# Start-up of the second convolution on the tensor engine: product order for the first image's leading row blocks, and the count of warm-up matmuls

A Trainium2 kernel in raw Bass, reviewed for correctness before it was run.

## The reference

~~~python
import numpy as np
import jax
import jax.numpy as jnp
def _softmax(x, axis=-1):
    return jax.nn.softmax(x, axis=axis)
def _gelu(x):
    return jax.nn.gelu(x, approximate=True)
def _silu(x):
    return jax.nn.silu(x)
def _sigmoid(x):
    return jax.nn.sigmoid(x)
def _layernorm(x, axis=-1, eps=1e-5):
    m = jnp.mean(x, axis=axis, keepdims=True)
    v = jnp.var(x, axis=axis, keepdims=True)
    return (x - m) / jnp.sqrt(v + eps)
def _scatter_add(tgt, idx, src, axis=0):
    return tgt.at[idx].add(src)
def _segment_sum(src, seg, n):
    return jax.ops.segment_sum(src, seg, n)
kernel_name = 'mk_conv_preact_d2_conv_nchw32_6c2059'
def setup_inputs(seed: int = 0):
    np.random.seed(seed)
    _w = jnp.asarray
    def _rec_inputs():
        import jax
        import jax.numpy as jnp
        _gk = jax.random.key(seed)
        x = -0.0002928 + 1 * jax.random.normal(jax.random.fold_in(_gk, 1), (8, 32, 128, 128), jnp.float32)
        return x
    x = _rec_inputs()
    def _L0_conv_setup():
        import jax, jax.numpy as jnp
        import numpy as np
        key = jax.random.key(seed)
        k1, k2, k3 = jax.random.split(key, 3)
        x = jax.random.normal(k1, (8, 32, 128, 128), dtype=jnp.float32)
        weight = jax.random.normal(k2, (32, 32, 3, 3), dtype=jnp.float32)
        bias = jax.random.normal(k3, (32,), dtype=jnp.float32)
        return {'x': x, 'weight': weight, 'bias': bias, 'stride': 1, 'padding': 1}
    _L0_conv_all = _L0_conv_setup()
    _L0_conv_in = {k: v for k, v in _L0_conv_all.items() if k in ('weight', 'bias', )}
    del _L0_conv_all
    def _L1_conv_setup():
        import jax, jax.numpy as jnp
        import numpy as np
        B, C_IN, H, W = (16, 32, 256, 256)
        C_OUT, KH, KW = (32, 3, 3)
        STRIDE = (1, 1)
        PADDING = (1, 1)
        key = jax.random.key(seed)
        kx, kw = jax.random.split(key)
        x = jax.random.normal(kx, (B, C_IN, H, W), dtype=jnp.float32)
        fan_in = C_IN * KH * KW
        bound = float(np.sqrt(6.0 / fan_in))
        weight = jax.random.uniform(kw, (C_OUT, C_IN, KH, KW), dtype=jnp.float32, minval=-bound, maxval=bound)
        bias = jnp.zeros((C_OUT,), dtype=jnp.float32)
        return {'x': x, 'weight': weight, 'bias': bias}
    _L1_conv_all = _L1_conv_setup()
    _L1_conv_in = {k: v for k, v in _L1_conv_all.items() if k in ('weight', 'bias', )}
    del _L1_conv_all
    return {
        "x": x,
        "L0_conv_weight": _L0_conv_in["weight"],
        "L0_conv_bias": _L0_conv_in["bias"],
        "L1_conv_weight": _L1_conv_in["weight"],
        "L1_conv_bias": _L1_conv_in["bias"],
    }
def reference(x, L0_conv_weight, L0_conv_bias, L1_conv_weight, L1_conv_bias):
    import jax
    import jax.numpy as jnp
    def _L0_conv_ref(x, weight, bias, stride, padding):
        import jax, jax.numpy as jnp
        import numpy as np
        B, C, H, W = x.shape
        O, _, K, _ = weight.shape
        fft_H = 2 ** int(np.ceil(np.log2(H + K - 1)))
        fft_W = 2 ** int(np.ceil(np.log2(W + K - 1)))
        px = jnp.pad(x, ((0, 0), (0, 0), (0, fft_H - H), (0, fft_W - W)))
        fx = jnp.fft.fft2(px, norm='ortho')
        pw = jnp.pad(weight, ((0, 0), (0, 0), (0, fft_H - K), (0, fft_W - K)))
        wf = jnp.fft.fft2(pw, norm='ortho')
        fout = jnp.einsum('bihw,oihw->bohw', fx, wf)
        sp = jnp.fft.ifft2(fout, norm='ortho').real
        out_h = (H + 2 * padding - K) // stride + 1
        out_w = (W + 2 * padding - K) // stride + 1
        sh = (fft_H - out_h) // 2
        sw = (fft_W - out_w) // 2
        out = sp[:, :, sh:sh + out_h, sw:sw + out_w]
        return out + bias[None, :, None, None]
    def _L1_conv_ref(x, weight, bias):
        import jax, jax.numpy as jnp
        import numpy as np
        B, C_IN, H, W = (16, 32, 256, 256)
        C_OUT, KH, KW = (32, 3, 3)
        STRIDE = (1, 1)
        PADDING = (1, 1)
        out = jax.lax.conv_general_dilated(x, weight, window_strides=STRIDE, padding=[(PADDING[0], PADDING[0]), (PADDING[1], PADDING[1])], dimension_numbers=('NCHW', 'OIHW', 'NCHW'))
        return out + bias[None, :, None, None]
    def _gn(v, G=16, eps=1e-5):
        B_, C_, H_, W_ = v.shape
        g = v.reshape(B_, G, C_ // G, H_, W_)
        m = jnp.mean(g, axis=(2, 3, 4), keepdims=True)
        s = jnp.var(g, axis=(2, 3, 4), keepdims=True)
        return ((g - m) / jnp.sqrt(s + eps)).reshape(v.shape)
    def _ln_c(v, eps=1e-6):
        m = jnp.mean(v, axis=1, keepdims=True)
        s = jnp.var(v, axis=1, keepdims=True)
        return (v - m) / jnp.sqrt(s + eps)
    def _ln_t(v, eps=1e-5):
        m = jnp.mean(v, axis=-1, keepdims=True)
        s = jnp.var(v, axis=-1, keepdims=True)
        return (v - m) / jnp.sqrt(s + eps)
    def _to_tokens(v):
        B_, C_, H_, W_ = v.shape
        return v.reshape(B_, C_, H_ * W_).transpose(0, 2, 1)
    def _from_tokens(t, like):
        B_, C_, H_, W_ = like.shape
        return t.transpose(0, 2, 1).reshape(B_, C_, H_, W_)
    x = x + _L0_conv_ref(_gn(x), L0_conv_weight, L0_conv_bias, 1, 1)
    x = x + _L1_conv_ref(_gn(x), L1_conv_weight, L1_conv_bias)
    return x
_drawn_inputs = setup_inputs
def setup_inputs(seed=0):
    import zlib
    import numpy as np
    out = dict(_drawn_inputs(seed))
    spreads = {'L1_conv_bias': (0.0, 0.1)}
    factors = {}
    for name, (base, spread) in spreads.items():
        noise = np.random.default_rng([zlib.crc32(name.encode()), seed]).standard_normal(out[name].shape)
        drawn = base * np.exp(spread * noise) if base else spread * noise
        out[name] = jnp.asarray(drawn.astype(out[name].dtype))
    for name, factor in factors.items():
        out[name] = (out[name] * factor).astype(out[name].dtype)
    return out
~~~

## The kernel before

This version passed the check below.

~~~python
from contextlib import ExitStack
import concourse.bass as bass
from concourse import mybir
F32 = mybir.dt.float32
F32R = mybir.dt.float32r
ALU = mybir.AluOpType
ACT = mybir.ActivationFunctionType
P = 128
SIDE = 65
CELLS = SIDE * SIDE
OUT = 64
VALID = OUT * OUT
REG = 34
SRC = SIDE - REG
EPS = 1e-5
FFT_SCALE = 1.0 / 256.0
PAD_K = CELLS / VALID
L0_ROWS = [(0, 12), (12, 11), (23, 11)]
L1_ROWS = 8
CH1 = OUT // L1_ROWS
HD_ROWS = [(0, 9)] + [(9 + 8 * k, 8) for k in range(7)]
PIECES = [(0, 12), (12, 34), (34, 48), (48, SIDE)]
STATS = [(0, 12, 0, REG, 0), (12, 11, 0, REG, 1), (23, 11, 0, REG, 1),
         (0, 12, REG, SIDE - REG, 0), (12, 11, REG, SIDE - REG, 1), (23, 11, REG, SIDE - REG, 1),
         (34, 7, 0, SIDE, 2), (41, 7, 0, SIDE, 2), (48, 6, 0, SIDE, 3), (54, 6, 0, SIDE, 3), (60, 5, 0, SIDE, 3)]
ORDER = sorted(range(len(STATS)), key=lambda k: STATS[k][4])
N0 = len(L0_ROWS)
EARLY = 5
EARLY2 = 6
FIRST_AT = 1
ROOT_AT = 6
SUMS_AT = 4
CONSTS0, CONSTS1 = 4, 2
WARM = (32, 12, 14, 14)
PRODUCTS = ("hh", "hl", "lh")
def conv_blocks(nc, x, w0, w1, ident, g, bias0, bias1, out):
    images = x.shape[0]
    with ExitStack() as ctx:
        def sb(name, shape, dt=F32):
            return ctx.enter_context(nc.sbuf_tensor(name, shape, dt))
        def ps(name, shape):
            return ctx.enter_context(nc.psum_tensor(name, shape, F32))
        def sem(name):
            return ctx.enter_context(nc.semaphore(name))
        xs = [sb(f"x_{p}", [P, SIDE, SIDE]) for p in range(2)]
        hi1 = [sb(f"hi1_{p}", [P, SIDE, SIDE], F32R) for p in range(2)]
        lo1 = [sb(f"lo1_{p}", [P, SIDE, SIDE], F32R) for p in range(2)]
        hl0 = sb("hl0", [P, 2, REG + 1, REG + 1], F32R)
        w0_base, w1_base = sb("w0_base", [P, 512]), sb("w1_base", [P, 512])
        identity = sb("identity", [P, 512])
        w_scaled = sb("w_scaled", [P, 512])
        w0_hi, w0_lo = sb("w0_hi", [P, 512], F32R), sb("w0_lo", [P, 512], F32R)
        w1_hi = [sb(f"w1_hi_{p}", [P, 512], F32R) for p in range(2)]
        w1_lo = [sb(f"w1_lo_{p}", [P, 512], F32R) for p in range(2)]
        group = sb("group", [P, P])
        b0, b1 = sb("b0", [P, 1]), sb("b1", [P, 1])
        b0_2, b0_sq = sb("b0_2", [P, 1]), sb("b0_sq", [P, 1])
        bn = [sb(f"bn_{p}", [P, len(STATS), 6]) for p in range(2)]
        mv = sb("mv", [P, 2])
        mom = sb("mom", [P, 4])
        tmp = sb("tmp", [P, 8])
        neg_mean0 = sb("neg_mean0", [P, 1])
        neg_mean1 = [sb(f"neg_mean1_{p}", [P, 1]) for p in range(2)]
        out_bias = [sb(f"out_bias_{p}", [P, 1]) for p in range(2)]
        var, std, rstd = sb("var", [P, 2]), sb("std", [P, 2]), sb("rstd", [P, 2])
        zeros = sb("zeros", [P, 512], mybir.dt.bfloat16)
        stage = sb("stage", [P, CH1 // 2, 2 * 512])
        ps1 = ps("ps1", [P, 4, 512])
        ps0 = ps("ps0", [P, N0, 512])
        psg = ps("psg", [P, 4])
        consts0_in, consts1_in = sem("consts0_in"), sem("consts1_in")
        zeros_ready = sem("zeros_ready")
        x_in = [[sem(f"x_in_{p}_{q}") for q in range(len(PIECES))] for p in range(2)]
        dve_done = sem("dve_done")
        moments, sums = sem("moments"), sem("sums")
        var_ready, std_ready = sem("var_ready"), sem("std_ready")
        mean1 = sem("mean1")
        hi0_ready, operands0, w1_ready = sem("hi0_ready"), sem("operands0"), sem("w1_ready")
        conv0 = sem("conv0")
        hd1_ready, lo1_ready = sem("hd1_ready"), sem("lo1_ready")
        conv1, evicted = sem("conv1"), sem("evicted")
        stored = [sem(f"stored_{k}") for k in range(CH1 // 2)]
        block = ctx.enter_context(nc.Block())
        loops = (images - 2) // 2
        def sums_at(j, par):
            return SUMS_AT + int(isinstance(j, int) and 2 * j + par == 0)
        @block.sync
        def _(sp):
            def load(j, par, behind=False, pieces=range(len(PIECES))):
                for q in pieces:
                    r0, r1 = PIECES[q]
                    if behind:
                        split = 1 + min(k for k, (first, rows) in enumerate(HD_ROWS) if first + rows >= r1)
                        sp.wait_ge(lo1_ready, CH1 * (2 * j + par - 2) + split)
                    sp.dma_start(xs[par][:, r0:r1, :].rearrange("p y x -> p (y x)"),
                                 x[2 * j + par, :, r0 * SIDE:r1 * SIDE]).then_inc(x_in[par][q], 16)
            def store(j, par, k, c0, c1):
                sp.wait_ge(evicted, CH1 * (2 * j + par) + 2 * k + c1)
                sp.dma_start(out[2 * j + par, :, (2 * k + c0) * 512:(2 * k + c1) * 512],
                             stage[:, k, c0 * 512:c1 * 512]).then_inc(stored[k], 16)
            load(0, 0)
            for dst, src in ((group, g), (b0, bias0), (b1, bias1), (w0_base, w0)):
                sp.dma_start(dst[:], src).then_inc(consts0_in, 16)
            load(0, 1)
            for dst, src in ((w1_base, w1), (identity, ident)):
                sp.dma_start(dst[:], src).then_inc(consts1_in, 16)
            load(1, 0, behind=True)
            def step(j, par, ahead, last=False):
                for k in range(CH1 // 2 - 1):
                    store(j, par, k, 0, 2)
                if ahead:
                    load(j + 1 + par, 1 - par, behind=True, pieces=[0])
                if last:
                    store(j, par, CH1 // 2 - 1, 0, 1)
                    store(j, par, CH1 // 2 - 1, 1, 2)
                else:
                    store(j, par, CH1 // 2 - 1, 0, 2)
                if ahead:
                    load(j + 1 + par, 1 - par, behind=True, pieces=range(1, len(PIECES)))
            with sp.Fori(0, loops - 1) as j:
                step(j, 0, True)
                step(j, 1, True)
            step(loops - 1, 0, True)
            step(loops - 1, 1, False)
            step(loops, 0, False)
            step(loops, 1, False, last=True)
            for k in range(CH1 // 2):
                sp.wait_ge(stored[k], 16 * (images + int(k == CH1 // 2 - 1)))
        @block.vector
        def _(dve):
            SETUP, SOURCE, SUMMED, CHAIN = 3, 4, 9, 11
            CHAIN_OF = {(True, True): CHAIN, (True, False): CHAIN - 2, (False, True): CHAIN - 2}
            count = {"base": 0, "n": 0}
            def begin(base):
                count.update(base=base, n=0)
            def done(ins):
                count["n"] += 1
                ins.then_inc(dve_done, 1)
            def settle():
                dve.wait_ge(dve_done, count["base"] + count["n"])
            def end(steps):
                assert count["n"] == steps, (count, steps)
            def aggregate(par):
                settle()
                nc.vector.memset(tmp[:, 0:1], 0.0)
                done(nc.vector.bn_aggr(mv[:], bn[par][:].rearrange("p k s -> p (k s)")))
                settle()
            def source_stats(j, par, which):
                X = xs[par]
                seen = -1
                for k in which:
                    r0, rows, c0, cols, piece = STATS[k]
                    if piece > seen:
                        dve.wait_ge(x_in[par][piece], 16 * (j + 1))
                        seen = piece
                    stats = nc.vector.bn_stats(bn[par][:, k, :], X[:, r0:r0 + rows, c0:c0 + cols])
                return stats
            def source_moments(j, par, base, which=ORDER):
                begin(base)
                done(source_stats(j, par, which))
                aggregate(par)
                done(nc.vector.tensor_scalar(mom[:, 0:1], mv[:, 0:1], PAD_K, None, ALU.mult))
                done(nc.vector.scalar_tensor_tensor(tmp[:, 0:1], mv[:, 0:1], mv[:, 0:1], mv[:, 1:2], ALU.mult, ALU.add))
                settle()
                nc.vector.tensor_scalar(mom[:, 2:3], tmp[:, 0:1], PAD_K, None, ALU.mult).then_inc(moments, 1)
                end(SOURCE)
            def summed_moments(j, par, base, last=False):
                begin(base)
                n = 2 * j + par
                X = xs[par]
                for k, (r0, rows) in enumerate(L0_ROWS):
                    dve.wait_ge(conv0, N0 * n + k + 1)
                    area = X[:, r0:r0 + rows, 0:REG]
                    done(nc.vector.tensor_tensor(area, area, ps0[:, k, 0:rows * REG].rearrange("p (y x) -> p y x", x=REG),
                                                 ALU.add))
                settle()
                nc.vector.memset(X[0:64, 0:1, 0:REG], 0.0)
                nc.vector.memset(X[0:32, 1:REG, 0:1], 0.0)
                done(nc.vector.memset(X[64:96, 0:REG, 0:1], 0.0))
                settle()
                for k, (r0, rows) in enumerate(L0_ROWS):
                    stats = nc.vector.bn_stats(bn[par][:, k, :], X[:, r0:r0 + rows, 0:REG])
                done(stats)
                aggregate(par)
                done(nc.vector.tensor_scalar(mom[:, 1:2], mv[:, 0:1], PAD_K, b0[:, 0:1], ALU.mult, ALU.add))
                done(nc.vector.scalar_tensor_tensor(tmp[:, 0:1], mv[:, 0:1], mv[:, 0:1], mv[:, 1:2], ALU.mult, ALU.add))
                settle()
                done(nc.vector.tensor_scalar(tmp[:, 1:2], mom[:, 1:2], b0_2[:, 0:1], b0_sq[:, 0:1], ALU.mult,
                                             ALU.subtract))
                settle()
                square = nc.vector.scalar_tensor_tensor(mom[:, 3:4], tmp[:, 0:1], PAD_K, tmp[:, 1:2], ALU.mult, ALU.add)
                if last:
                    square.then_inc(moments, 1)
                end(SUMMED)
            def pad(par, first, end):
                X = xs[par]
                edges = ((0, 64, X[0:64, 0, :]), (64, 128, X[64:128, SIDE - 1, :]),
                         (0, 32, X[0:32, 1:SIDE, 0]), (64, 96, X[64:96, 0:SIDE - 1, 0]),
                         (32, 64, X[32:64, 1:SIDE, SIDE - 1]), (96, 128, X[96:128, 0:SIDE - 1, SIDE - 1]))
                for p0, p1, edge in edges[first:end]:
                    mean = neg_mean1[par][p0:p1, 0:1].broadcast_to([p1 - p0, edge.shape[1]])
                    fill = nc.vector.tensor_scalar(edge, mean, -1.0, None, ALU.mult)
                return fill
            def chain(s, one, zero, base):
                begin(base)
                if one:
                    j1, par = one
                    n1 = 2 * j1 + par
                if zero:
                    j0, par0 = zero
                    n0 = 2 * j0 + par0
                dve.wait_ge(sums, s + 1)
                if one:
                    wait_before(evicted, CH1, j1, par)
                    done(nc.vector.tensor_tensor(neg_mean1[par][:], b0[:], psg[:, 1:2], ALU.subtract))
                done(nc.vector.tensor_copy(tmp[:, 0:2], psg[:, 0:2]))
                if zero:
                    nc.vector.tensor_scalar(neg_mean0[:], psg[:, 0:1], -1.0, None, ALU.mult)
                settle()
                done(nc.vector.tensor_tensor(tmp[:, 2:4], tmp[:, 0:2], tmp[:, 0:2], ALU.mult))
                if one:
                    pad(par, 0, 1)
                settle()
                done(nc.vector.tensor_tensor(tmp[:, 4:6], psg[:, 2:4], tmp[:, 2:4], ALU.subtract))
                if one:
                    pad(par, 1, 2)
                settle()
                nc.vector.tensor_scalar(var[:], tmp[:, 4:6], 0.0, EPS, ALU.max, ALU.add).then_inc(var_ready, 1)
                if one:
                    nc.vector.tensor_tensor(out_bias[par][:], b1[:], psg[:, 1:2], ALU.add)
                    pad(par, 2, 6).then_inc(mean1, 1)
                dve.wait_ge(std_ready, s + 1)
                r = tmp[:, 0:2]
                done(nc.vector.reciprocal(r, std[:]))
                settle()
                done(nc.vector.scalar_tensor_tensor(tmp[:, 2:4], r, -0.5, r, ALU.mult, ALU.mult))
                settle()
                done(nc.vector.tensor_tensor(tmp[:, 4:6], tmp[:, 2:4], var[:], ALU.mult))
                settle()
                done(nc.vector.scalar_tensor_tensor(rstd[:], tmp[:, 4:6], 1.5, r, ALU.add, ALU.mult))
                settle()
                def operands_of_block0():
                    X = xs[par0]
                    z = hl0[:].bitcast(F32)
                    def zero_padding(part):
                        nc.vector.memset(z[64:128, part, REG - 1:REG, 0:REG], 0.0)
                        nc.vector.memset(z[32:64, part, 0:REG, REG - 1:REG], 0.0)
                        return nc.vector.memset(z[96:128, part, 0:REG - 1, REG - 1:REG], 0.0)
                    done(nc.vector.tensor_scalar(w0_hi[:], w0_base[:], rstd[:, 0:1], None, ALU.mult))
                    dve.wait_ge(hi0_ready, n0 + 1)
                    zero_padding(0).then_inc(operands0, 1)
                    settle()
                    nc.vector.scalar_tensor_tensor(w0_lo[:], w0_base[:], rstd[:, 0:1], w0_hi[:].bitcast(F32), ALU.mult,
                                                   ALU.subtract).then_inc(operands0, 1)
                    dve.wait_ge(operands0, 3 * n0 + 1)
                    done(nc.vector.scalar_tensor_tensor(hl0[:, 1, 0:REG, 0:REG], X[:, SRC:SIDE, SRC:SIDE],
                                                        neg_mean0[:, 0:1], hl0[:, 0, 0:REG, 0:REG].bitcast(F32), ALU.add,
                                                        ALU.subtract))
                    settle()
                    zero_padding(1).then_inc(operands0, 1)
                def weights_of_block1():
                    wait_before(conv1, CH1, j1, par)
                    nc.vector.scalar_tensor_tensor(w1_hi[par][:], w1_base[:], rstd[:, 1:2], identity[:], ALU.mult,
                                                   ALU.add).then_inc(w1_ready, 1)
                    done(nc.vector.scalar_tensor_tensor(w_scaled[:], w1_base[:], rstd[:, 1:2], identity[:], ALU.mult,
                                                        ALU.add))
                    settle()
                    dve.wait_ge(w1_ready, 2 * n1 + 1)
                    nc.vector.tensor_tensor(w1_lo[par][:], w_scaled[:], w1_hi[par][:].bitcast(F32),
                                            ALU.subtract).then_inc(w1_ready, 1)
                if zero:
                    operands_of_block0()
                if one:
                    weights_of_block1()
                end(CHAIN_OF[bool(zero), bool(one)])
            def wait_before(s, per, j, par):
                if not (isinstance(j, int) and j == 0):
                    dve.wait_ge(s, per * (2 * j + par - 1))
            nc.vector.memset(zeros[:], 0.0).then_inc(zeros_ready, 1)
            nc.vector.memset(hl0[:].bitcast(F32), 0.0)
            nc.vector.memset(mom[:], 0.0)
            source_moments(0, 0, 0)
            begin(SOURCE)
            dve.wait_ge(consts0_in, CONSTS0 * 16)
            done(nc.vector.tensor_scalar(w0_base[:], w0_base[:], FFT_SCALE, None, ALU.mult))
            done(nc.vector.tensor_scalar(b0_2[:], b0[:], 2.0, None, ALU.mult))
            done(nc.vector.tensor_tensor(b0_sq[:], b0[:], b0[:], ALU.mult))
            settle()
            at = SOURCE + SETUP
            chain(0, None, (0, 0), at)
            at += CHAIN_OF[True, False]
            source_stats(0, 1, ORDER[:EARLY])
            summed_moments(0, 0, at, last=True)
            at += SUMMED
            dve.wait_ge(consts1_in, CONSTS1 * 16)
            chain(1, (0, 0), None, at)
            at += CHAIN_OF[False, True]
            source_moments(0, 1, at, ORDER[EARLY:])
            at += SOURCE
            chain(2, None, (0, 1), at)
            source_stats(1, 0, ORDER[:EARLY2])
            first = at + CHAIN_OF[True, False]
            def step(j, par, two):
                n = 2 * j + par
                at = first + (SUMMED + SOURCE + CHAIN) * n
                summed_moments(j + par, 1 - par, at, last=not two)
                if two:
                    started = EARLY2 if isinstance(n, int) and n == 0 else 0
                    source_moments(j + 1, par, at + SUMMED, ORDER[started:])
                chain(n + 3, (j + par, 1 - par), (j + 1, par) if two else None, at + SUMMED + (SOURCE if two else 0))
            step(0, 0, True)
            with dve.Fori(0, loops - 1) as j:
                step(j, 1, True)
                step(j + 1, 0, True)
            step(loops - 1, 1, True)
            step(loops, 0, False)
        @block.scalar
        def _(act):
            def root(s):
                act.wait_ge(var_ready, s + 1)
                nc.scalar.activation(std[:], var[:], ACT.Sqrt).then_inc(std_ready, 1)
            def high0(j, par):
                nc.scalar.activation(hl0[:, 0, 0:REG, 0:REG], xs[par][:, SRC:SIDE, SRC:SIDE], ACT.Identity,
                                     bias=neg_mean0[:, 0:1]).then_inc(hi0_ready, 1)
            def high1(j, par, k):
                n = 2 * j + par
                if k == 0:
                    act.wait_ge(mean1, n + 1)
                    if not (isinstance(j, int) and j == 0):
                        act.wait_ge(conv1, CH1 * (n - 1))
                r0, rows = HD_ROWS[k]
                src = xs[par][:, r0:r0 + rows, :]
                nc.scalar.activation(hi1[par][:, r0:r0 + rows, :], src, ACT.Identity, bias=neg_mean1[par][:, 0:1])
                nc.scalar.activation(src, src, ACT.Identity, bias=neg_mean1[par][:, 0:1]).then_inc(hd1_ready, 1)
            def evict(j, par, k):
                n = 2 * j + par
                act.wait_ge(conv1, CH1 * n + k + 1)
                if k % 2 == 0 and not (isinstance(n, int) and n == 0):
                    act.wait_ge(stored[k // 2], 16 * n)
                nc.scalar.activation(stage[:, k // 2, 512 * (k % 2):512 * (k % 2) + 512], ps1[:, k % 4, :], ACT.Identity,
                                     bias=out_bias[par][:, 0:1]).then_inc(evicted, 1)
            root(0)
            high0(0, 0)
            root(1)
            for k in range(CH1):
                if k == ROOT_AT:
                    root(2)
                    high0(0, 1)
                high1(0, 0, k)
            def step(j, par, one, two):
                at = sums_at(j, par)
                for k in range(CH1):
                    evict(j, par, k)
                    if k == at and one:
                        root(2 * j + par + 3)
                    if k >= at and one:
                        for part in range(CH1 * (k - at) // (CH1 - at), CH1 * (k + 1 - at) // (CH1 - at)):
                            high1(j + par, 1 - par, part)
                            if part == 0 and two:
                                high0(j + 1, par)
            step(0, 0, True, True)
            with act.Fori(0, loops - 1) as j:
                step(j, 1, True, True)
                step(j + 1, 0, True, True)
            step(loops - 1, 1, True, True)
            step(loops, 0, True, False)
            step(loops, 1, False, False)
        @block.gpsimd
        def _(pool):
            def low1(j, par):
                n = 2 * j + par
                for k, (r0, rows) in enumerate(HD_ROWS):
                    pool.wait_ge(hd1_ready, CH1 * n + k + 1)
                    if k == 0 and not (isinstance(j, int) and j == 0):
                        pool.wait_ge(conv1, CH1 * (n - 1))
                    part = slice(r0, r0 + rows)
                    nc.gpsimd.tensor_tensor(lo1[par][:, part, :], xs[par][:, part, :],
                                            hi1[par][:, part, :].bitcast(F32), ALU.subtract).then_inc(lo1_ready, 1)
            low1(0, 0)
            low1(0, 1)
            with pool.Fori(1, images // 2) as j:
                low1(j, 0)
                low1(j, 1)
        @block.tensor
        def _(pe):
            def group_sums(s):
                pe.wait_ge(moments, s + 1)
                nc.tensor.matmul(psg[:], group[:], mom[:], start=True, stop=True).then_inc(sums, 1)
            def block0(n):
                for hl in PRODUCTS:
                    pe.wait_ge(operands0, 3 * n + {"hh": 1, "hl": 2, "lh": 3}[hl])
                    for k, (r0, rows) in enumerate(L0_ROWS):
                        acc = ps0[:, k, 0:rows * REG].rearrange("p (y x) -> p y x", x=REG)
                        for s in range(4):
                            w = (w0_lo if hl == "hl" else w0_hi)[:, s * P:(s + 1) * P]
                            y, c = r0 + s // 2, s % 2
                            d = hl0[:, int(hl == "lh"), y:y + rows, c:c + REG]
                            mm = nc.tensor.matmul(acc, w, d, start=(hl == "hh" and s == 0), stop=(hl == "lh" and s == 3))
                        if hl == "lh":
                            mm.then_inc(conv0, 1)
            def block1(j, par, k, products=PRODUCTS):
                n = 2 * j + par
                if not (isinstance(n, int) and n == 0 and k < 4):
                    pe.wait_ge(evicted, CH1 * n + k - 3)
                for hl in products:
                    if hl == "hh":
                        pe.wait_ge(hd1_ready, CH1 * n + k + 1)
                    if hl == "lh":
                        pe.wait_ge(lo1_ready, CH1 * n + k + 1)
                    elif k == 0:
                        pe.wait_ge(w1_ready, 2 * n + {"hh": 1, "hl": 2}[hl])
                    for s in range(4):
                        w = (w1_lo if hl == "hl" else w1_hi)[par][:, s * P:(s + 1) * P]
                        y, c = k * L1_ROWS + s // 2, s % 2
                        d = (lo1 if hl == "lh" else hi1)[par][:, y:y + L1_ROWS, c:c + OUT]
                        mm = nc.tensor.matmul(ps1[:, k % 4, :], w, d, start=(hl == "hh" and s == 0),
                                              stop=(hl == "lh" and s == 3))
                if "lh" in products:
                    mm.then_inc(conv1, 1)
            def keep_warm(products):
                for _ in range(products):
                    nc.tensor.matmul(ps1[:, 3, :], zeros[:, 0:P], zeros[:], start=True, stop=True)
            pe.wait_ge(zeros_ready, 1)
            keep_warm(WARM[0])
            pe.wait_ge(consts0_in, CONSTS0 * 16)
            group_sums(0)
            keep_warm(WARM[1])
            block0(0)
            keep_warm(WARM[2])
            group_sums(1)
            keep_warm(WARM[3])
            def step(j, par, one, two):
                n = 2 * j + par
                for k in range(CH1):
                    if isinstance(n, int) and n == 0 and k < 2:
                        if k == 0:
                            block1(j, par, 0, PRODUCTS[:1])
                            block1(j, par, 1, PRODUCTS[:1])
                        block1(j, par, k, PRODUCTS[1:])
                    else:
                        block1(j, par, k)
                    if k == FIRST_AT and isinstance(n, int) and n == 0:
                        group_sums(2)
                    if k == FIRST_AT + 1 and isinstance(n, int) and n == 0:
                        block0(1)
                    if k == sums_at(j, par) and one:
                        group_sums(n + 3)
                if two:
                    block0(n + 2)
            step(0, 0, True, True)
            with pe.Fori(0, loops - 1) as j:
                step(j, 1, True, True)
                step(j + 1, 0, True, True)
            step(loops - 1, 1, True, True)
            step(loops, 0, True, False)
            step(loops, 1, False, False)
def kernel(x, L0_conv_weight, L0_conv_bias, L1_conv_weight, L1_conv_bias):
    import numpy as np
    import concourse.bacc as bacc
    from concourse.bass_utils import run_bass_kernel_spmd
    x = np.asarray(x)
    B, C, H, W = x.shape
    padded = np.zeros((B, C, H + 2, W + 2), x.dtype)
    padded[:, :, 1:-1, 1:-1] = x
    cells = padded.reshape(B, C, SIDE, 2, SIDE, 2).transpose(0, 3, 5, 1, 2, 4)
    def toeplitz(weight, tap):
        weight = np.asarray(weight)
        big = np.zeros((2, 2, C, 2, 2, 2, 2, C), weight.dtype)
        for a, b, sy, sx, c, d in np.ndindex(2, 2, 2, 2, 2, 2):
            kh, kw = tap(sy, a, c), tap(sx, b, d)
            if 0 <= kh < 3 and 0 <= kw < 3:
                big[a, b, :, sy, sx, c, d, :] = weight[:, :, kh, kw].T
        return big.reshape(P, 4 * P)
    def tap1(s, a, c):
        return 2 * s + a - c
    def tap0(s, a, c):
        return 2 + c - 2 * s - a
    centre = np.zeros((C, C, 3, 3), np.float32)
    centre[np.arange(C), np.arange(C), 1, 1] = 1.0
    channel = np.arange(P) % C
    same_group = (channel[:, None] // 2 == channel[None, :] // 2).astype(np.float32)
    arrays = {
        "x": np.ascontiguousarray(cells).reshape(B, P, CELLS),
        "w0": toeplitz(L0_conv_weight, tap0),
        "w1": toeplitz(L1_conv_weight, tap1),
        "ident": toeplitz(centre, tap1),
        "g": same_group / np.float32(8),
        "bias0": np.tile(np.asarray(L0_conv_bias), 4).reshape(P, 1),
        "bias1": np.tile(np.asarray(L1_conv_bias), 4).reshape(P, 1),
    }
    nc = bacc.Bacc("TRN2", target_bir_lowering=False, num_devices=1)
    args = [nc.dram_tensor(name, a.shape, F32, kind="ExternalInput").ap() for name, a in arrays.items()]
    out = nc.dram_tensor("out", (B, P, VALID), F32, kind="ExternalOutput").ap()
    conv_blocks(nc, *args, out)
    r = run_bass_kernel_spmd(nc, [arrays], core_ids=[0])
    got = r.results[0]["out"].reshape(B, 2, 2, C, OUT, OUT)
    return got.transpose(0, 3, 4, 1, 5, 2).reshape(B, C, H, W)
~~~

## The change

The kernel runs two group-normalised residual 3x3 convolutions per image. Each is a set of Toeplitz matmuls split into the products `hh`, `hl` and `lh` of rounded high and low parts. This version drops the special order for the first two row blocks of the first image, so `block1` always runs all three products of one row block before the next. It also issues one fewer warm-up matmul before the first `block1`, keeping the array busy for about the time the operands need to arrive.

~~~diff
--- before.py
+++ after.py
@@ -30,9 +30,9 @@
 FIRST_AT = 1
 ROOT_AT = 6
 SUMS_AT = 4
 CONSTS0, CONSTS1 = 4, 2
-WARM = (32, 12, 14, 14)
+WARM = (32, 12, 14, 13)
 PRODUCTS = ("hh", "hl", "lh")
 def conv_blocks(nc, x, w0, w1, ident, g, bias0, bias1, out):
     images = x.shape[0]
     with ExitStack() as ctx:
@@ -397,13 +397,13 @@
                             d = hl0[:, int(hl == "lh"), y:y + rows, c:c + REG]
                             mm = nc.tensor.matmul(acc, w, d, start=(hl == "hh" and s == 0), stop=(hl == "lh" and s == 3))
                         if hl == "lh":
                             mm.then_inc(conv0, 1)
-            def block1(j, par, k, products=PRODUCTS):
+            def block1(j, par, k):
                 n = 2 * j + par
                 if not (isinstance(n, int) and n == 0 and k < 4):
                     pe.wait_ge(evicted, CH1 * n + k - 3)
-                for hl in products:
+                for hl in PRODUCTS:
                     if hl == "hh":
                         pe.wait_ge(hd1_ready, CH1 * n + k + 1)
                     if hl == "lh":
                         pe.wait_ge(lo1_ready, CH1 * n + k + 1)
@@ -414,10 +414,9 @@
                         y, c = k * L1_ROWS + s // 2, s % 2
                         d = (lo1 if hl == "lh" else hi1)[par][:, y:y + L1_ROWS, c:c + OUT]
                         mm = nc.tensor.matmul(ps1[:, k % 4, :], w, d, start=(hl == "hh" and s == 0),
                                               stop=(hl == "lh" and s == 3))
-                if "lh" in products:
-                    mm.then_inc(conv1, 1)
+                mm.then_inc(conv1, 1)
             def keep_warm(products):
                 for _ in range(products):
                     nc.tensor.matmul(ps1[:, 3, :], zeros[:, 0:P], zeros[:], start=True, stop=True)
             pe.wait_ge(zeros_ready, 1)
@@ -431,15 +430,9 @@
             keep_warm(WARM[3])
             def step(j, par, one, two):
                 n = 2 * j + par
                 for k in range(CH1):
-                    if isinstance(n, int) and n == 0 and k < 2:
-                        if k == 0:
-                            block1(j, par, 0, PRODUCTS[:1])
-                            block1(j, par, 1, PRODUCTS[:1])
-                        block1(j, par, k, PRODUCTS[1:])
-                    else:
-                        block1(j, par, k)
+                    block1(j, par, k)
                     if k == FIRST_AT and isinstance(n, int) and n == 0:
                         group_sums(2)
                     if k == FIRST_AT + 1 and isinstance(n, int) and n == 0:
                         block0(1)
~~~

## The check

The check is the build for the chip, then a run in the instruction-level simulator with its race detector on. The run must end, and the outputs must be finite and agree with the reference within bounds. The ways it can end:

A. it passes
B. a data race: two accesses to the same memory (SBUF, PSUM or DRAM) that nothing orders, a PSUM bank conflict among them
C. a semaphore race: a wait that different increments can meet, or an increment or clear that is not ordered with a wait and can change what the wait sees
D. deadlock or hang: instructions wait on each other for ever, whether the build finds the cycle, the simulator stops, or the run times out
E. NaN or inf turns up in an output or on the way
F. wrong values: finite, but they differ from the reference by more than the check allows
G. a read of memory that was never written or still holds another tile's data, or an access out of bounds
H. the build refuses the kernel: no space, an operand or instruction that the hardware rules do not allow, or a check of the builder such as low-precision accumulation
I. the chip stops the program with an error

## The review, before the run

Only the PE stream changes. For image 0 the old order was hh(0), hh(1), hl+lh(0), hl+lh(1). The new order is hh, hl, lh of block 0, then of block 1, which every later image already used. The last `keep_warm` goes from 14 to 13 matmuls.

**Deadlock, the first suspicion.** PE now needs `w1_ready` 2 and `lo1_ready` 1 before it starts hh of block 1.
- `w1_ready` 1 and 2 both come from `weights_of_block1` in `chain(1, (0, 0), None, at)`. That chain waits on `sums` 2 (`group_sums(1)`, earlier on PE) and `std_ready` 2 (ACT `root(1)`, before any `high1`). With `j1 == 0`, `wait_before` is skipped.
- `lo1_ready` 1 comes from Pool once `hd1_ready` is 1, and 2 once it is 2. ACT issues `high1` 0 to 5 before it blocks in `root(2)`.
- `root(2)` needs `var_ready` 3, hence `sums` 3, hence `group_sums(2)`, which PE issues after block 1. Blocks 0 and 1 need only `hd1_ready` 2, `lo1_ready` 2 and `w1_ready` 2, all available before ACT blocks.
- `group_sums(2)` needs `moments` 3, from `source_moments(0, 1, at, ORDER[EARLY:])`. That follows `chain(1)` on DVE and needs only loaded input.
- Block 2 needs `hd1_ready` 3. `block0(1)` follows and waits for `high0(0, 1)`, which ACT reaches after `root(2)`. Block 4 waits for `evicted` 1, which ACT reaches after `high1` 7.

No cycle is left.

**Semaphore counts.** `mm.then_inc(conv1, 1)` stands after the `for hl in PRODUCTS` loop, so it fires once per call. That gives 8 per image, matching `CH1 * n + k + 1` in `evict` and `CH1 * (n - 1)` in the reuse waits. Previously the hh-only calls did not increment and the other calls did, so the totals are equal. No call still passes a `products` argument to `block1`; `keep_warm` has its own parameter of that name.

**Ordering lost by the move.** The first `conv1` increment no longer implies that PE saw `hd1_ready` 2. Its only consumer at value 1 is `evict(0, 0, 0)` on ACT, which stands behind `root(2)`, and so behind `group_sums(2)`. DVE and Pool first wait on `conv1` at 8, when all eight row blocks are finished. By `group_sums(2)` PE has made the same set of waits as before, so everything hanging on `sums` 3 is ordered as it was.

**PSUM.** `ps1` takes 4 banks, `ps0` 3 and `psg` 1, which makes 8. Row block k owns bank `k % 4`. `start=(hl == "hh" and s == 0)` opens each group and `stop` closes it at the end of lh, so there is one open group per bank. `keep_warm` writes bank 3 earlier in PE order, and block 3 reopens that bank with `start`. ACT does not read bank 3 before `conv1` 4. Bank reuse at k = 4 waits for `evicted` 1.

**Reads of hi1 and lo1.** Row block k reads rows up to 8k + 8. `HD_ROWS` through chunk k ends at row 9 + 8k, exclusive, so `hd1_ready` k + 1 and `lo1_ready` k + 1 cover it. Later blocks inherit the `w1_ready` waits made at k = 0.

**Buffers not touched by the edit.** `xs` reloads are guarded by `lo1_ready`. The reuse of `hl0` and `w0_hi` goes through `sums`, since PE issues `group_sums` after the preceding `block0`. `stage` is guarded by `stored`. PE reads none of `xs`, `stage` or `out_bias`, and the edit leaves their guards as they were.

**Numerics.** Each bank still accumulates hh, hl, lh in the same order of s, so the sums are the same as before. The warm-up products are never read, so 13 instead of 14 affects only time.

**Least trusted place.** The hand-built start-up chain between `root(2)`, `group_sums(2)` and `block0(1)` deserves the least trust. Its dependencies close with the values above. A latent race exposed by shifted timing is the remaining doubt, and no unordered pair turned up.

Chances: A 95%, B 1.5%, C 0.5%, D 1.5%, E 0.3%, F 0.5%, G 0.2%, H 0.3%, I 0.2%.

Forecast: A

## The result

The version passed the check.

## Which parts matter

Each of these was run through the same check:

- the change without its part at lines 34 to 34 (from `WARM = (32, 12, 14, 14)`) of the kernel before: passed the check
- the change without its part at lines 401 to 401 (from `def block1(j, par, k, products=PRODUCTS):`) of the kernel before: passed the check

## Why

The change alters only the order of the PE stream for image 0 and the number of warm-up matmuls. It holds because every wait that moved earlier is met by work that does not depend on PE's later instructions.

**Start-up chain.** In the new order PE needs `w1_ready` 2 and `lo1_ready` 1 before hh of row block 1.
- Both `w1_ready` increments come from `weights_of_block1` in `chain(1, (0, 0), None, at)`. That chain needs `sums` 2, which `group_sums(1)` gives earlier on PE, and `std_ready` 2 from `root(1)`.
- Pool gives `lo1_ready` 1 once `hd1_ready` is 1.
- ACT runs `high1` 0 to 5, then stops in `root(2)` because `ROOT_AT = 6`.
- `root(2)` needs `var_ready` 3, which needs `sums` 3 from `group_sums(2)`. PE issues that right after row block 1, because `FIRST_AT = 1`.
- Row blocks 0 and 1 need at most `hd1_ready` 2, `lo1_ready` 2 and `w1_ready` 2. All three are reachable before ACT stops.

The margin here is countable. `pe.wait_ge(evicted, CH1 * n + k - 3)` first bites at k = 4, and ACT reaches its first `evict` only after `root(2)`. If `FIRST_AT` were 4, `block1(j, par, 4)` would stand before `group_sums(2)` on PE, and `root(2)` would stand before the first `evict` on ACT. PE would then wait for `evicted` 1 while ACT waited for `var_ready` 3, and neither could move (not run).

**The `conv1` count.** `mm.then_inc(conv1, 1)` stands after the loop over `PRODUCTS`, so each call gives one increment, or 8 per image. This matches `act.wait_ge(conv1, CH1 * n + k + 1)` and the reuse waits `CH1 * (n - 1)`. The old guard `if "lh" in products:` was needed only while some calls ran hh alone. Had those calls stayed while the guard went, `conv1` would have run two ahead once row block 1 was done. The first two `evict` calls would still stand behind `root(2)`, and so behind `group_sums(2)`, but the `evict` of a later row block could have read an unfinished bank (not run). Putting the increment inside the loop would have given 24 per image, with similar harm (not run).

**PSUM and sums.** Each bank still receives hh, hl, lh with s from 0 to 3. The first matmul has `start=(hl == "hh" and s == 0)`, so the accumulation order within a bank is unchanged. Row blocks 0 to 3 use banks 0 to 3. The old order had groups open in banks 0 and 1 together; the new order has one open in `ps1` at a time. The warm-up zeros go to bank 3 on the same engine, before row block 3 reopens that bank.

**Ordering carried by PE.** By `group_sums(2)` PE has passed the same waits as in the old order, so what hangs on `sums` 3 stays ordered. The first `conv1` increment no longer implies that `hd1_ready` 2 was seen. The only wait met at that value is ACT's own first `evict`, which stands behind `root(2)`, and so behind `group_sums(2)`.

**What the runs show.** The whole change passed. It also passed with the `WARM` line left as before, so with the new order the count of 14 or 13 makes no difference to this check. It passed with the old `block1` signature as well, which fits the code: no remaining call passes `products`, and the loop uses `PRODUCTS`.

The run with the old `WARM` line is the reordering without the new warm-up count, and it passed. Beyond these passes, the safety of the reordering rests on the trace above. Nothing shown gives times, so whether the start-up became faster or slower is not settled.

## On a chip

The pass does not say whether 13 warm-up matmuls and the simpler order keep the array at full clock. The Trainium skill, "TensorE: Matmul & The Clock Gate", describes a free-running activity window, so the moment of warm-up varies from run to run. By the code, correctness rests on semaphores and not on that timing, but no chip run is shown.

## The review in hindsight

The forecast was right. The deciding step was the start-up trace: "Blocks 0 and 1 need only `hd1_ready` 2, `lo1_ready` 2 and `w1_ready` 2, all available before ACT blocks." It placed `root(2)` and `group_sums(2)` in code order and compared the waits with values reachable before the stop.

The second step that counted was the check that `mm.then_inc(conv1, 1)` fires once per call, together with the check that no call still passes `products`. The run with the old signature agrees with the latter.

The review also asked what the first `conv1` increment had implied under the old order, and closed that by naming its only consumer. No real flaw shows. It could have added how far `FIRST_AT` may move before the chain locks, since that gives the margin in numbers.

## What to carry to other kernels

When work on one engine is reordered, list the waits that now come earlier and check that each can be met before any other engine stops on something the reordered engine issues later. When a split call is merged back, recount the increments per call and look for callers that still use the old parameter. Here the full change passed, and so did the runs that kept the old warm-up count or the old signature, so neither of those two lines is needed for this check to pass.
